# A change to a kernel

A Trainium2 kernel in raw Bass. Each change is traced through the code before it is run; then its result is given, and at the end why.

## The inputs

From the reference program:

~~~python
kernel_name = 'mk_macaron_d1_jaxref_r8_f149ac'
_drawn_inputs = setup_inputs
def setup_inputs(seed: int=0):
    np.random.seed(seed)
    _w = jnp.asarray
    def _L0_attn_setup():
        import jax, jax.numpy as jnp
        import numpy as np
        H = 512
        D = H // 4
        key = jax.random.key(seed)
        k1, k2, k3, k4, k5 = jax.random.split(key, 5)
        x = jax.random.normal(k1, (4, 512, H), dtype=jnp.float32)
        s_in = 1.0 / np.sqrt(H)
        Wqkv = jax.random.normal(k2, (H, 3 * D), dtype=jnp.float32) * s_in
        bqkv = jax.random.normal(k3, (3 * D,), dtype=jnp.float32) * 0.01
        Wo = jax.random.normal(k4, (D, H), dtype=jnp.float32) * (1.0 / np.sqrt(D))
        bo = jax.random.normal(k5, (H,), dtype=jnp.float32) * 0.01
        return {'x': x, 'Wqkv': Wqkv, 'bqkv': bqkv, 'Wo': Wo, 'bo': bo}
    _L0_attn_in = _L0_attn_setup()
    def _L0_ffn_setup():
        import jax, jax.numpy as jnp
        import numpy as np
        TOP_K = 2
        key = jax.random.key(seed)
        k0, k1, k2 = jax.random.split(key, 3)
        B, S, D, H, E = (4, 256, 512, 512, 8)
        sc = 1.0 / np.sqrt(D).astype(np.float32)
        x = jax.random.normal(k0, (B, S, D), dtype=jnp.float32)
        W_gate = jax.random.normal(k1, (D, E), dtype=jnp.float32) * sc
        b_gate = jnp.zeros((E,), dtype=jnp.float32)
        W_e = jax.random.normal(k2, (E, D, H), dtype=jnp.float32) * sc
        b_e = jnp.zeros((E, H), dtype=jnp.float32)
        return {'x': x, 'W_gate': W_gate, 'b_gate': b_gate, 'W_e': W_e, 'b_e': b_e}
    _L0_ffn_in = _L0_ffn_setup()
    _d = {'L0_attn_x': _L0_attn_in['x'], 'L0_attn_Wqkv': _L0_attn_in['Wqkv'], 'L0_attn_bqkv': _L0_attn_in['bqkv'], 'L0_attn_Wo': _L0_attn_in['Wo'], 'L0_attn_bo': _L0_attn_in['bo'], 'L0_ffn_W_gate': _L0_ffn_in['W_gate'], 'L0_ffn_b_gate': _L0_ffn_in['b_gate'], 'L0_ffn_W_e': _L0_ffn_in['W_e'], 'L0_ffn_b_e': _L0_ffn_in['b_e']}
    _x0 = _d['L0_attn_x']
    _d['L0_attn_x'] = jax.random.normal(jax.random.fold_in(jax.random.key(seed), 1), (4, 256, 512), dtype=_x0.dtype)
    del _x0
    return _d
def setup_inputs(seed=0):
    import zlib
    import numpy as np
    out = dict(_drawn_inputs(seed))
    spreads = {'L0_ffn_b_gate': (0.0, 0.1), 'L0_ffn_b_e': (0.0, 0.1)}
    factors = {'L0_attn_bqkv': 2.964, 'L0_attn_bo': 4.171}
    for name, (base, spread) in spreads.items():
        noise = np.random.default_rng([zlib.crc32(name.encode()), seed]).standard_normal(out[name].shape)
        drawn = base * np.exp(spread * noise) if base else spread * noise
        out[name] = jnp.asarray(drawn.astype(out[name].dtype))
    for name, factor in factors.items():
        out[name] = (out[name] * factor).astype(out[name].dtype)
    return out
~~~

## The kernel

This version passes the check below. Parts that the changes do not touch are left out, as marked.

~~~python
from contextlib import ExitStack
import concourse.bass as bass
from concourse import mybir
P = 128
ALU = mybir.AluOpType
ACT = mybir.ActivationFunctionType
F32 = mybir.dt.float32
F32R = mybir.dt.float32r
BF16 = mybir.dt.bfloat16
I32 = mybir.dt.int32
U32 = mybir.dt.uint32
AX_X = mybir.AxisListType.X
EPS = 1e-5
TOP_K = 2
def macaron_kernel(nc, x_in, w_qkv, b_qkv, w_o, b_o, w_gate, b_gate, w_e, b_e, out):
    B, S, H = x_in.shape
    E, _, HO = w_e.shape
    D = w_o.shape[0]
    T = B * S
    NT = T // P
    NC = H // P
    TB = S // P
    J = NT * TOP_K
    JB = TB * TOP_K
    NS = T * TOP_K // P + E - 1
    WE = NC * H
    SCALE = float(D) ** -0.5
    HALF_MEAN = 0.5 / TOP_K
    NO_PAIR = 2 * TOP_K * T
    assert S == 2 * P and D == P and HO == H and H == 512 and NT <= 8 and NT % 2 == 0
    assert T & (T - 1) == 0
    x_rows = x_in.rearrange("b s h -> (b s) h")
    out_rows = out.rearrange("b s h -> (b s) h")
    with ExitStack() as ctx:
        def sb(name, shape, dt=F32, at=ctx):
            return at.enter_context(nc.sbuf_tensor(name, shape, dt))
        def psum(name, shape):
            return ctx.enter_context(nc.psum_tensor(name, shape, F32))
        def sem(name):
            return ctx.enter_context(nc.semaphore(name))
        xn_dram = [nc.dram_tensor(f"xn_dram{f}", [T, H], F32, kind="Internal") for f in range(2)]
        z_dram = [nc.dram_tensor(f"z_dram{f}", [TOP_K * T, H], F32, kind="Internal") for f in range(2)]
        XN = 4
        XG = 4
        YB = 4
        ZB = 2
        ZT = 6
        MR = 8
# ... lines 49 to 65 left out
        neg_half = sb("neg_half", [P, TB])
        logit_t = sb("logit_t", [E, S])
        top = sb("top", [P, TB, 8])
        topi = sb("topi", [P, TB, 8], U32)
        topf = sb("topf", [P, TB, TOP_K])
        onehot = sb("onehot", [P, NT, TOP_K, E], BF16)
        ident = sb("ident", [P, P])
        before = sb("before", [P, P], BF16)
        ones = sb("ones", [P, P], BF16)
        ones_row = sb("ones_row", [1, P])
        iota_e = sb("iota_e", [P, E])
        iota_r = sb("iota_r", [P, P], BF16)
        iota_t = sb("iota_t", [P, NS])
        thresh = sb("thresh", [P, E, NT])
        place_id = sb("place_id", [P, 2, J])
        zeros_e = sb("zeros_e", [P, E])
        ntile = sb("ntile", [P, E])
        incl = sb("incl", [P, E])
        excl = sb("excl", [P, E])
        rank_f = sb("rank_f", [P, J])
        rank_u = sb("rank_u", [P, J], U32)
        slot_r = sb("slot_r", [P, J], U32)
        rank_t = sb("rank_t", [P, J], U32)
        start_t = sb("start_t", [P, J])
        slot_t = sb("slot_t", [P, J])
        place_lo = sb("place_lo", [P, NS])
        place = sb("place", [P, NS], U32)
        tok = sb("tok", [P, NS], U32)
        eid_f = sb("eid_f", [1, NS])
        eid = sb("eid", [1, NS], I32)
        nmax = sb("nmax", [P, TB])
        smax = sb("smax", [P, TB])
        psumrow = sb("psumrow", [P, TB])
        pinv = sb("pinv", [P, TB])
        with ExitStack() as shared:
            xn = sb("xn", [P, XN, H], at=shared)
            xt_gate = sb("xt_gate", [P, NC, S], at=shared)
            with ExitStack() as part:
                picked = sb("picked", [P, NT, TOP_K, E], at=part)
                row_hot = sb("row_hot", [P, J, P], BF16, at=part)
                mark = sb("mark", [P, 2, J, NS], BF16, at=part)
                above = sb("above", [P, E, NT], at=part)
                in_tile = sb("in_tile", [P, J, NS], at=part)
                passed = sb("passed", [1, NS, E], at=part)
                xn_more = sb("xn_more", [P, NT - XN, H], at=part)
            with ExitStack() as part:
                z_att = sb("z_att", [P, ZB, TOP_K, H], at=part)
                xt_att = sb("xt_att", [P, NC, S], at=part)
                qk = sb("qk", [P, 2, S], at=part)
                v_ring = [sb(f"v{i}", [P, TB, D], at=part) for i in range(2)]
                prob = sb("prob", [P, TB, S], at=part)
                pt = sb("pt", [P, TB, S], at=part)
                ot = prob[:, 0, :]
        with ExitStack() as shared:
            xg = sb("xg", [P, XG, H], at=shared)
            xt_hi = sb("xt_hi", [P, 2, H], F32R, at=shared)
            xt_lo = sb("xt_lo", [P, 2, H], F32R, at=shared)
            ypre = sb("ypre", [P, 2, H], at=shared)
            yrow = sb("yrow", [P, YB, H], at=shared)
        with ExitStack() as shared:
            z_end = sb("z_end", [P, ZT, TOP_K, H], at=shared)
        ZR = [z_att, z_end]
        tp_ps = [psum(f"tp_ps{i}", [P, 512]) for i in range(2)]
        y0_ps = psum("y0_ps", [P, 512])
        qk_ps = psum("qk_ps", [P, 512])
        v_ps = psum("v_ps", [P, 512])
        sp_ps = psum("sp_ps", [P, 512])
        g_ps = psum("g_ps", [P, 512])
        rk_ps = psum("rk_ps", [P, 512])
        y_ps = [y0_ps, qk_ps]
        be_ps = [y0_ps, qk_ps, v_ps, sp_ps]
        gate_ps = g_ps[0:E, 0:S]
        logit_ps = g_ps[:, S:S + TB * E].rearrange("p (t e) -> p t e", e=E)
        rank = rk_ps[:, 0:(NT + 1) * E].rearrange("p (t e) -> p t e", e=E)
        list_ps = g_ps[:, 0:2 * NS].rearrange("p (a t) -> p a t", a=2)
        CONSTS = 11
        ATT_LOADS = 5
        x_in_sem = [sem(f"x_loaded{b}") for b in range(B)]
        gate_in = sem("gate_weights_loaded")
        be_in = sem("be_loaded")
        raw_in = [sem(f"raw_loaded{n}") for n in range(2 * E)]
        att_in = sem("attention_weights_loaded")
        const_made = sem("const_made")
        const_step = sem("const_step")
        be_done = sem("be_done")
        be_copied = sem("be_copied")
        be_copied_act = sem("be_copied_act")
        hi_made = sem("hi_made")
# ... lines 154 to 167 left out
        rank_done = sem("rank_done")
        rank_read = sem("rank_read")
        mark_made = sem("mark_made")
# ... lines 171 to 199 left out
        def of(kind, b):
            return [(kind, i) for i in range(TB * b, TB * (b + 1))]
# ... lines 202 to 211 left out
        def xn_slot(n):
            return n if n < NT else n % XN
        def xn_at(n):
            s = xn_slot(n)
            return xn[:, s, :] if s < XN else xn_more[:, s - XN, :]
        def last_in_slot(n):
            return next((m for m in range(n - 1, -1, -1) if xn_slot(m) == xn_slot(n)), None)
        def stores_from(s, upto):
            return sum(1 for n in range(upto) if xn_slot(n) == s and norms[n][0] != "att")
        WARM_ATT = 12
        WARM = 20
        AHEAD = 5
        DVE_HALVES = [1, 3, 5, 11, 12, 13, 14, 15]
        POOL_HALVES = [n for n in range(2 * E) if n not in DVE_HALVES]
        BE_ACT = [E - 2, E - 1]
        def half(w, n):
            return w[:, n * (WE // 2):(n + 1) * (WE // 2)]
        def split_lo(eng, n, done):
            eng.wait_ge(hi_made, n + 1)
            eng.tensor_tensor(half(wlo, n), half(raw, n), half(whi, n).bitcast(F32),
                              ALU.subtract).then_inc(done, 1)
        HEAD, STEP = 2, 4
        LOOPS = (NS - 1 - HEAD) // STEP
        REST = HEAD + LOOPS * STEP
        def slot_uses(ring, s):
            return sum(1 for t in range(NS) if t % ring == s)
        block = ctx.enter_context(nc.Block())
        @block.sync
        def _(sp):
            for b in range(B):
                sp.dma_start(x[:, TB * b:TB * (b + 1), :],
                             x_rows[b * S:(b + 1) * S, :].rearrange("(t p) h -> p t h", p=P)
                             ).then_inc(x_in_sem[b], 16)
            for n in range(2 * E):
                if n >= AHEAD:
                    sp.wait_ge(hi_made, n - AHEAD + 1)
                rows = w_e[n // 2].rearrange("(c p) h -> p c h", p=P)
                sp.dma_start(half(raw, n).rearrange("p (c h) -> p c h", h=H),
                             rows[:, NC // 2 * (n % 2):NC // 2 * (n % 2 + 1), :]
                             ).then_inc(raw_in[n], 16)
            sp.dma_start(wqkv[:], w_qkv.rearrange("(c p) n -> p c n", p=P)).then_inc(att_in, 16)
            sp.dma_start(wo[:], w_o).then_inc(att_in, 16)
            def load_z(f, i):
                ring = (ZB, ZT)[f]
                if i == 0:
                    for s in range(YB):
                        sp.wait_ge(scattered[s], 16 * (f + 1) * slot_uses(YB, s))
                if i >= ring:
                    sp.wait_ge(x_ffn, f * NT + i - ring + 1)
                sp.dma_start(ZR[f][:, i % ring, :, :],
                             z_dram[f].rearrange("(k t p) h -> t p k h", k=TOP_K, p=P)[i]
                             ).then_inc(z_in[f][i % ring], 16)
            for i in range(NT):
                load_z(0, i)
            for i in range(min(ZT, NT)):
                load_z(1, i)
            for i in range(NT):
                sp.wait_ge(x_ffn, NT + i + 1)
                sp.dma_start(out_rows[i * P:(i + 1) * P, :], x[:, i, :]).then_inc(out_stored, 16)
                if i + ZT < NT:
                    load_z(1, i + ZT)
            sp.wait_ge(out_stored, 16 * NT)
        @block.gpsimd
        def _(pool):
            steps = [0]
            def link(ins):
                steps[0] += 1
                ins.then_inc(const_step, 1)
                pool.wait_ge(const_step, steps[0])
            pool.memset(ones_row[:], 1.0).then_inc(const_made, 1)
            link(pool.memset(ident[:], 0.0))
            pool.affine_select(out=ident[:], in_=ident[:], compare_op=ALU.not_equal, fill=1.0, base=0,
                               pattern=[[-1, P]], channel_multiplier=1).then_inc(const_made, 1)
            pool.memset(neg_half[:], -0.5).then_inc(const_made, 1)
            pool.iota(iota_e[:], pattern=[[1, E]], base=0, channel_multiplier=0,
                      allow_small_or_imprecise_dtypes=True).then_inc(const_made, 1)
            link(pool.memset(ones[:], 1.0))
            pool.affine_select(out=before[:], in_=ones[:], compare_op=ALU.is_gt, fill=0.0, base=0,
                               pattern=[[1, P]], channel_multiplier=-1).then_inc(const_made, 1)
            pool.iota(iota_r[:], pattern=[[1, P]], base=0, channel_multiplier=0,
                      allow_small_or_imprecise_dtypes=True).then_inc(const_made, 1)
            pool.iota(iota_t[:], pattern=[[1, NS]], base=0, channel_multiplier=0,
                      allow_small_or_imprecise_dtypes=True).then_inc(const_made, 1)
            pool.iota(thresh[:], pattern=[[0, E], [P, NT]], base=0, channel_multiplier=0,
                      allow_small_or_imprecise_dtypes=True).then_inc(const_made, 1)
            pool.iota(place_id[:, 0, :], pattern=[[0, J]], base=0, channel_multiplier=1,
                      allow_small_or_imprecise_dtypes=True).then_inc(const_made, 1)
            pool.iota(place_id[:, 1, :].rearrange("p (t k) -> p t k", k=TOP_K), pattern=[[P, NT], [T, TOP_K]],
                      base=-NO_PAIR, channel_multiplier=0,
                      allow_small_or_imprecise_dtypes=True).then_inc(const_made, 1)
            pool.memset(zeros_e[:], 0.0).then_inc(const_made, 1)
            def deviations(kind, b):
                n = norm_no[(kind, TB * b)]
                s = n % MR
                pool.wait_ge(var_made, n // TB + 1)
                if n >= MR:
                    pool.wait_ge(xn_made, n - MR + TB)
                pool.tensor_tensor(rstd[:, s:s + TB], var_eps[:, s:s + TB], neg_half[:], ALU.pow
                                   ).then_inc(rstd_made, 1)
            def gather(f, t):
                if t >= XG:
                    pool.wait_ge(tp_full, use_no[(f"exp{f}", t - XG)] + 1)
                pool.indirect_dma_start(
                    out=xg[:, t % XG, :], out_offset=None, in_=xn_dram[f][:, :],
                    in_offset=bass.IndirectOffsetOnAxis(ap=tok[:, t:t + 1], axis=0)
                ).then_inc(gathered[t % XG], 16)
            def scatter(f, t):
                pool.wait_ge(yrow_made, f * NS + t + 1)
                pool.indirect_dma_start(
                    out=z_dram[f][:, :], out_offset=bass.IndirectOffsetOnAxis(ap=place[:, t:t + 1], axis=0),
                    in_=yrow[:, t % YB, :], in_offset=None, bounds_check=TOP_K * T - 1, oob_is_err=False
                ).then_inc(scattered[t % YB], 16)
            def experts(f):
                pool.wait_ge(tok_made, f + 1)
                for s in range(NT):
                    pool.wait_ge(xn_stored[s], 16 * stores_from(s, len(norms) if f else NT))
                for t in range(XG):
                    gather(f, t)
                for t in range(NS):
                    if t + XG < NS:
                        gather(f, t + XG)
                    scatter(f, t)
            def sum_z(i):
                pool.wait_ge(z_in[0][i % ZB], 16 * (i // ZB + 1))
                z = ZR[0][:, i % ZB, :, :]
                pool.tensor_tensor(z[:, 0, :], z[:, 0, :], z[:, 1, :], ALU.add).then_inc(z_summed, 1)
            def add_bo(b):
                for i in range(TB * b, TB * (b + 1)):
                    pool.wait_ge(xn_made, norm_no[("att", i)] + 1)
                    pool.tensor_tensor(x[:, i, :], x[:, i, :], bo_bc[:], ALU.add).then_inc(bo_added, 1)
            def attention_input(b):
                for i in range(TB * b, TB * (b + 1)):
                    sum_z(i)
                deviations("att", b)
# ... lines 346 to 349 left out
            experts(0)
            pool.wait_ge(att_in, 16 * ATT_LOADS)
            attention_input(0)
            attention_input(1)
# ... lines 354 to 367 left out
        def _(act):
            act.dma_start(be_bc[0:1, :], b_e.rearrange("(a e) h -> a (e h)", a=1)).then_inc(be_in, 16)
            act.dma_start(wg[:], w_gate.rearrange("(c p) e -> p c e", p=P)).then_inc(gate_in, 16)
            act.dma_start(bg[:], b_gate.rearrange("(e a) -> e a", a=1),
                          allow_slow_non_contiguous=True).then_inc(gate_in, 16)
            def split_hi(n):
                act.wait_ge(raw_in[n], 16)
                act.activation(half(whi, n), half(raw, n), ACT.Copy).then_inc(hi_made, 1)
# ... lines 376 to 405 left out
            def experts(f):
                n0 = use_no[(f"exp{f}", 0)]
                def hi_rows(t, full, done):
                    act.wait_ge(tp_full, full)
                    if done is not None:
                        act.wait_ge(exp_done, done)
                    act.activation(xt_hi[:, t % 2, :], tp_ps[(n0 + t) % 2][:], ACT.Copy
                                   ).then_inc(tp_copied, 1)
                def relu(t, made, sent):
                    act.wait_ge(ypre_made, made)
                    if sent is not None:
                        act.wait_ge(scattered[t % YB], sent)
                    act.activation(yrow[:, t % YB, :], ypre[:, t % 2, :], ACT.Relu,
                                   scale=HALF_MEAN).then_inc(yrow_made, 1)
                def sent(t):
                    return 16 * (f * slot_uses(YB, t % YB) + t // YB)
                def tile(t):
                    if t + 1 < NS:
                        hi_rows(t + 1, n0 + t + 2, f * NS + t or None)
                    relu(t, f * NS + t + 1, sent(t) or None)
                hi_rows(0, n0 + 1, None)
                for t in range(HEAD + STEP):
                    tile(t)
                with act.Fori(1, LOOPS) as r:
                    for j in range(STEP):
                        t = HEAD + j
                        hi_rows(t + 1, r * STEP + (n0 + t + 2), r * STEP + (f * NS + t))
                        relu(t, r * STEP + (f * NS + t + 1), r * (16 * STEP // YB) + sent(t))
                for t in range(REST, NS):
                    tile(t)
# ... lines 436 to 465 left out
            act.dma_start(bqk[:], b_qkv[0:2 * D].rearrange("(j d) -> d j", j=2),
                          allow_slow_non_contiguous=True).then_inc(att_in, 16)
            act.dma_start(bv_bc[:], b_qkv[2 * D:3 * D].partition_broadcast(P)).then_inc(att_in, 16)
            act.dma_start(bo_bc[:], b_o.partition_broadcast(P)).then_inc(att_in, 16)
# ... lines 470 to 484 left out
                act.activation(pt[:].rearrange("p t s -> p (t s)"), sp_ps[:], ACT.Copy
                               ).then_inc(pt_copied, 1)
                act.wait_ge(ot_done, b + 1)
                act.activation(ot, sp_ps[:, 0:S], ACT.Copy).then_inc(ot_copied, 1)
                if b:
                    copy_gate(1, b - 1)
            copy_logits(1, B - 2)
            copy_gate(1, B - 1)
            copy_logits(1, B - 1)
            experts(1)
        @block.tensor
        def _(pe):
            def warm_up(n):
                for _ in range(n):
                    pe.matmul(rk_ps[:], ones[:], ones[:].unsqueeze(1).broadcast_to([P, 4, P]),
                              start=True, stop=True)
            def broadcast_be(e):
                if e >= len(be_ps):
                    pe.wait_ge(be_copied, e - len(be_ps) + 1)
                pe.matmul(be_ps[e % len(be_ps)][:], ones_row[:], be_bc[0:1, e * H:(e + 1) * H],
                          start=True, stop=True).then_inc(be_done, 1)
            def transpose_xn(kind, b):
                for i in range(TB * b, TB * (b + 1)):
                    n, m = use_no[(kind, i)], norm_no[(kind, i)]
                    pe.wait_ge(xn_made, m + 1)
                    if n >= 2:
                        if n - 2 in exp_uses:
                            pe.wait_ge(xt_made, exp_uses[n - 2] + 1)
                        else:
                            pe.wait_ge(tp_copied, n - 1)
                    for c in range(NC):
                        last = pe.transpose(tp_ps[n % 2][:, c * P:(c + 1) * P],
                                            xn_at(m)[:, c * P:(c + 1) * P], ident[:])
                    last.then_inc(tp_full, 1)
            exp_uses = {n: int(kind[-1]) * NS + t for n, (kind, t) in enumerate(uses) if kind[:3] == "exp"}
            def gate(f, b):
                pe.wait_ge(tp_copied, use_no[(f"g{f}", TB * (b + 1) - 1)] + 1)
                if f * B + b:
                    pe.wait_ge(logit_read, f * B + b)
                for c in range(NC):
                    last = pe.matmul(gate_ps, wg[:, c, :], xt_gate[:, c, :],
                                     start=(c == 0), stop=(c == NC - 1))
                last.then_inc(gate_done, 1)
            def transpose_logits(f, b):
                pe.wait_ge(gate_copied, f * B + b + 1)
                for i in range(TB):
                    last = pe.transpose(logit_ps[:, i, :], logit_t[:, i * P:(i + 1) * P], ident[0:E, 0:E])
                last.then_inc(logit_done, 1)
            def count(f, b):
                pe.wait_ge(onehot_made, f * B + b + 1)
                if b:
                    pe.wait_ge(rank_read, f * (B + 1) + b)
                elif f:
                    pe.wait_ge(rank_read, B + 1)
                for i in range(TB * b, TB * (b + 1)):
                    for k in range(TOP_K):
                        pe.matmul(rank[:, i, :], before[:], onehot[:, i, k, :],
                                  start=(i == 0 and k == 0), stop=False, skip_group_check=True)
                        rest = onehot[:, i, k, :].unsqueeze(1).broadcast_to([P, NT - i, E])
                        last = pe.matmul(rank[:, i + 1:NT + 1, :], ones[:], rest,
                                         start=False, stop=(i == NT - 1 and k == TOP_K - 1),
                                         skip_group_check=True)
                last.then_inc(rank_done, 1)
            def token_list(f):
                for j in range(J):
                    if j % (J // 2) == 0:
                        pe.wait_ge(mark_made, 2 * f + j // (J // 2) + 1)
                    if j % JB == 0:
                        pe.wait_ge(row_hot_made, (f * J + j) // JB + 1)
                    last = pe.matmul(list_ps, row_hot[:, j, :], mark[:, :, j, :],
                                     start=(j == 0), stop=(j == J - 1))
                last.then_inc(list_done, 1)
                warm_up(WARM)
            def experts(f):
                n0 = use_no[(f"exp{f}", 0)]
                def transposes(t, landed, free_sem, free):
                    pe.wait_ge(gathered[t % XG], landed)
                    pe.wait_ge(free_sem, free)
                    for c in range(NC):
                        last = pe.transpose(tp_ps[(n0 + t) % 2][:, c * P:(c + 1) * P],
                                            xg[:, t % XG, c * P:(c + 1) * P], ident[:])
                    last.then_inc(tp_full, 1)
                def product(t, tile_no, made, read):
                    e = pe.value_load(eid[0:1, bass.ds(tile_no, 1)], min_val=0, max_val=E - 1)
                    pe.wait_ge(xt_made, made)
                    if read is not None:
                        pe.wait_ge(ypre_made, read)
                    n = 0
                    for rows, w in ((xt_hi, whi), (xt_hi, wlo), (xt_lo, whi)):
                        for c in range(NC):
                            last = pe.matmul(y_ps[t % 2][:], rows[:, t % 2, c * P:(c + 1) * P],
                                             w[:, bass.ds(e * WE + c * H, H)],
                                             start=(n == 0), stop=(n == 3 * NC - 1))
                            n += 1
                    last.then_inc(exp_done, 1)
                def landed(t):
                    return 16 * (f * slot_uses(XG, t % XG) + t // XG + 1)
                def tile(t):
                    if t + 1 < NS:
                        if t:
                            transposes(t + 1, landed(t + 1), xt_made, f * NS + t)
                        else:
                            transposes(t + 1, landed(t + 1), tp_copied, n0)
                    product(t, t, f * NS + t + 1, f * NS + t - 1 if f or t >= 2 else None)
                transposes(0, landed(0), tp_copied, n0 - 1)
                pe.wait_ge(eid_made, f + 1)
                if f == 0:
                    pe.wait_ge(lo_made_dve, len(DVE_HALVES))
                    pe.wait_ge(lo_made_pool, len(POOL_HALVES))
                    pe.wait_ge(be_copied, E - len(BE_ACT))
                    pe.wait_ge(be_copied_act, len(BE_ACT))
                for t in range(HEAD):
                    tile(t)
                with pe.Fori(0, LOOPS) as r:
                    for j in range(STEP):
                        t = HEAD + j
                        transposes(t + 1, r * (16 * STEP // XG) + landed(t + 1), xt_made,
                                   r * STEP + (f * NS + t))
                        product(t, r * STEP + t, r * STEP + (f * NS + t + 1), r * STEP + (f * NS + t - 1))
                for t in range(REST, NS):
                    tile(t)
            def project_qk(b):
                pe.wait_ge(tp_copied, use_no[("att", TB * (b + 1) - 1)] + 1)
                if b:
                    pe.wait_ge(qk_copied, 2 * b)
                else:
                    pe.wait_ge(ypre_made, NS)
                if b >= 2:
                    pe.wait_ge(x_att, TB * (b - 1))
                for j in range(2):
                    for c in range(NC):
                        last = pe.matmul(qk_ps[:, j * S:(j + 1) * S], wqkv[:, c, j * D:(j + 1) * D],
                                         xt_att[:, c, :], start=(c == 0), stop=(c == NC - 1))
                last.then_inc(qk_done, 1)
            def project_v(b):
                if b:
                    pe.wait_ge(v_made, b)
                for i in range(TB):
                    for c in range(NC):
                        last = pe.matmul(v_ps[:, i * D:(i + 1) * D], xt_att[:, c, i * P:(i + 1) * P],
                                         wqkv[:, c, 2 * D:3 * D], start=(c == 0), stop=(c == NC - 1))
                last.then_inc(v_done, 1)
            def scores(b):
                pe.wait_ge(qk_copied, 2 * (b + 1))
                if b:
                    pe.wait_ge(ot_copied, b)
                for q in range(TB):
                    last = pe.matmul(sp_ps[:, q * S:(q + 1) * S], qk[:, 0, q * P:(q + 1) * P],
                                     qk[:, 1, :], start=True, stop=True)
                last.then_inc(score_done, 1)
            def transpose_prob(b):
                pe.wait_ge(prob_made, TB * (b + 1))
                for k in range(TB):
                    for q in range(TB):
                        last = pe.transpose(sp_ps[:, k * S + q * P:k * S + (q + 1) * P],
                                            prob[:, q, k * P:(k + 1) * P], ident[:])
                last.then_inc(pt_done, 1)
            def mix_v(b):
                pe.wait_ge(pt_copied, b + 1)
                pe.wait_ge(v_made, b + 1)
                for k in range(TB):
                    last = pe.matmul(sp_ps[:, 0:S], v_ring[b % 2][:, k, :], pt[:, k, :],
                                     start=(k == 0), stop=(k == TB - 1))
                last.then_inc(ot_done, 1)
            def project_out(b):
                pe.wait_ge(ot_copied, b + 1)
# ... lines 651 to 653 left out
                for q in range(TB):
                    pe.matmul(y_ps[q][:], ot[:, q * P:(q + 1) * P], wo[:], start=True, stop=True
                              ).then_inc(wo_done, 1)
            pe.wait_ge(const_made, CONSTS)
            warm_up(6)
            pe.wait_ge(be_in, 16)
# ... lines 660 to 670 left out
                if b:
                    count(0, b - 1)
            broadcast_be(biases.pop(0))
            transpose_logits(0, B - 1)
            count(0, B - 1)
            broadcast_be(biases.pop(0))
            token_list(0)
            experts(0)
            pe.wait_ge(z_in[0][0], 16)
            warm_up(WARM_ATT)
            pe.wait_ge(att_in, 16 * ATT_LOADS)
            transpose_xn("att", 0)
            project_qk(0)
            project_v(0)
            for b in range(B):
                if b + 1 < B:
                    transpose_xn("att", b + 1)
                scores(b)
                if b >= 2:
                    gate(1, b - 2)
                if b + 1 < B:
                    project_qk(b + 1)
                if b >= 2:
                    transpose_logits(1, b - 2)
                transpose_prob(b)
                if b + 1 < B:
                    project_v(b + 1)
                mix_v(b)
                if b:
                    transpose_xn("g1", b - 1)
                project_out(b)
                if b >= 2:
                    count(1, b - 2)
            gate(1, B - 2)
            transpose_logits(1, B - 2)
            transpose_xn("g1", B - 1)
            count(1, B - 2)
            gate(1, B - 1)
            transpose_logits(1, B - 1)
            count(1, B - 1)
            token_list(1)
            experts(1)
        @block.vector
        def _(dve):
            steps = [0]
            def step(ins):
                steps[0] += 1
                ins.then_inc(dve_step, 1)
                return steps[0]
            def link(ins):
                dve.wait_ge(dve_step, step(ins))
            def copy_be(e):
                dve.wait_ge(be_done, e + 1)
                dve.tensor_copy(be_bc[:, e * H:(e + 1) * H], be_ps[e % len(be_ps)][:]).then_inc(be_copied, 1)
            def moments(kind, b):
                n = norm_no[(kind, TB * b)]
                s = n % MR
                read = [step(dve.bn_stats(stats[:, s + i, :], x[:, TB * b + i, :])) for i in range(TB)]
                for i in range(TB):
                    dve.wait_ge(dve_step, read[i])
                    last = step(dve.bn_aggr(mv[:, s + i, :], stats[:, s + i, :]))
                dve.wait_ge(dve_step, last)
                if n >= MR:
                    dve.wait_ge(rstd_made, (n - MR) // TB + 1)
                dve.tensor_scalar(var_eps[:, s:s + TB], mv[:, s:s + TB, 1], EPS, None,
                                  ALU.add).then_inc(var_made, 1)
            def normalise(kind, b):
                for i in range(TB * b, TB * (b + 1)):
                    n = norm_no[(kind, i)]
                    s = n % MR
                    if last_in_slot(n) is not None:
                        dve.wait_ge(tp_full, use_no[norms[last_in_slot(n)]] + 1)
                        if stores_from(xn_slot(n), n):
                            dve.wait_ge(xn_stored[xn_slot(n)], 16 * stores_from(xn_slot(n), n))
                    dve.wait_ge(rstd_made, n // TB + 1)
                    dve.tensor_scalar(xn_at(n), x[:, i, :], mv[:, s, 0:1], rstd[:, s:s + 1],
                                      ALU.subtract, ALU.mult).then_inc(xn_made, 1)
            def choose(f, b):
                m = f * B + b
                dve.wait_ge(logit_done, m + 1)
                tops = [step(dve.max(top[:, i, :], logit_ps[:, i, :])) for i in range(TB)]
                for i in range(TB):
                    dve.wait_ge(dve_step, tops[i])
                    last = dve.max_index(topi[:, i, :], top[:, i, :], logit_ps[:, i, :])
                    if i + 1 < TB:
                        step(last)
                last.then_inc(logit_read, 1)
                dve.wait_ge(logit_read, m + 1)
                link(dve.tensor_copy(topf[:], topi[:, :, 0:TOP_K]))
                dve.tensor_tensor(onehot[:, TB * b:TB * (b + 1), :, :],
                                  iota_e[:].unsqueeze(1).unsqueeze(1).broadcast_to([P, TB, TOP_K, E]),
                                  topf[:].unsqueeze(3).broadcast_to([P, TB, TOP_K, E]),
                                  ALU.is_equal).then_inc(onehot_made, 1)
            def pair_columns(b):
                return slice(JB * b, JB * (b + 1))
            def pick_rank(f, b):
                tiles = slice(TB * b, TB * (b + 1))
                dve.wait_ge(rank_done, f * B + b + 1)
                dve.tensor_tensor(picked[:, tiles], onehot[:, tiles],
                                  rank[:, tiles, :].unsqueeze(2).broadcast_to([P, TB, TOP_K, E]),
                                  ALU.mult).then_inc(rank_read, 1)
            def sum_rank(b):
                tiles = slice(TB * b, TB * (b + 1))
                return dve.tensor_reduce(rank_f[:, pair_columns(b)],
                                         picked[:, tiles].rearrange("p t k e -> p (t k) e"), AX_X, ALU.add)
            def rank_to_int(b):
                return dve.tensor_copy(rank_u[:, pair_columns(b)], rank_f[:, pair_columns(b)])
            def rank_row(b):
                return dve.tensor_single_scalar(slot_r[:, pair_columns(b)], rank_u[:, pair_columns(b)],
                                                P - 1, ALU.bitwise_and)
# ... lines 781 to 783 left out
            def split_rank(f, b):
                pick_rank(f, b)
                dve.wait_ge(rank_read, f * (B + 1) + b + 1)
                link(sum_rank(b))
                link(rank_to_int(b))
                rank_row(b).then_inc(row_made, 1)
                step(rank_tile(b))
            def row_hots(f, b):
                dve.wait_ge(row_made, f * B + b + 1)
                dve.tensor_tensor(row_hot[:, pair_columns(b), :],
                                  iota_r[:].unsqueeze(1).broadcast_to([P, JB, P]),
                                  slot_r[:, pair_columns(b)].unsqueeze(2).broadcast_to([P, JB, P]),
                                  ALU.is_equal).then_inc(row_hot_made, 1)
            def route(f, halves_left):
                pick_rank(f, B - 1)
                dve.tensor_tensor(above[:], rank[:, NT, :].unsqueeze(2).broadcast_to([P, E, NT]),
                                  thresh[:], ALU.is_gt).then_inc(rank_read, 1)
                dve.wait_ge(rank_read, (f + 1) * (B + 1))
                rank_step = step(sum_rank(B - 1))
                tile_step = step(dve.tensor_reduce(ntile[:], above[:], AX_X, ALU.add))
                dve.wait_ge(dve_step, rank_step)
                rank_step = step(rank_to_int(B - 1))
                dve.wait_ge(dve_step, tile_step)
                tile_step = step(dve.tensor_tensor_scan(incl[:], ntile[:], zeros_e[:], 0.0, ALU.add, ALU.add))
                dve.wait_ge(dve_step, rank_step)
                rank_row(B - 1).then_inc(row_made, 1)
                dve.wait_ge(dve_step, tile_step)
                tile_step = step(dve.tensor_tensor(excl[:], incl[:], ntile[:], ALU.subtract))
                rank_step = step(rank_tile(B - 1))
                dve.wait_ge(dve_step, tile_step)
                link(dve.tensor_tensor(picked[:], onehot[:], excl[:].unsqueeze(1).unsqueeze(1)
                                       .broadcast_to([P, NT, TOP_K, E]), ALU.mult))
                link(dve.tensor_reduce(start_t[:], picked[:].rearrange("p t k e -> p (t k) e"), AX_X, ALU.add))
                link(dve.tensor_tensor(slot_t[:], start_t[:], rank_t[:], ALU.add))
                link(dve.tensor_tensor(in_tile[:], iota_t[:].unsqueeze(1).broadcast_to([P, J, NS]),
                                       slot_t[:].unsqueeze(2).broadcast_to([P, J, NS]), ALU.is_equal))
                for h in range(2):
                    js = slice(J // 2 * h, J // 2 * (h + 1))
                    dve.tensor_tensor(mark[:, :, js, :],
                                      in_tile[:, js, :].unsqueeze(1).broadcast_to([P, 2, J // 2, NS]),
                                      place_id[:, :, js].unsqueeze(3).broadcast_to([P, 2, J // 2, NS]),
                                      ALU.mult).then_inc(mark_made, 1)
                    if h == 0:
                        row_hots(f, B - 1)
                link(dve.tensor_tensor(passed[:], iota_t[0:1, :].unsqueeze(2).broadcast_to([1, NS, E]),
                                       incl[0:1, :].unsqueeze(1).broadcast_to([1, NS, E]), ALU.is_ge))
                link(dve.tensor_reduce(eid_f[:], passed[:], AX_X, ALU.add))
                dve.tensor_scalar(eid[:], eid_f[:], float(E - 1), None, ALU.min).then_inc(eid_made, 1)
                dve.wait_ge(list_done, f + 1)
                link(dve.tensor_scalar(place_lo[:], list_ps[:, 0, :], float(NO_PAIR), None, ALU.add))
                link(dve.tensor_tensor(place[:], list_ps[:, 1, :], place_lo[:], ALU.add))
                dve.tensor_single_scalar(tok[:], place[:], T - 1, ALU.bitwise_and).then_inc(tok_made, 1)
                for n in halves_left:
                    split_lo(dve, n, lo_made_dve)
            def experts(f):
                n0 = use_no[(f"exp{f}", 0)]
                def lo_rows(t, copied):
                    dve.wait_ge(tp_copied, copied)
                    dve.tensor_tensor(xt_lo[:, t % 2, :], tp_ps[(n0 + t) % 2][:],
                                      xt_hi[:, t % 2, :].bitcast(F32), ALU.subtract).then_inc(xt_made, 1)
                def bias(t, tile_no, done, used):
                    e = dve.value_load(eid[0:1, bass.ds(tile_no, 1)], min_val=0, max_val=E - 1)
                    dve.wait_ge(exp_done, done)
                    if used is not None:
                        dve.wait_ge(yrow_made, used)
                    dve.tensor_tensor(ypre[:, t % 2, :], y_ps[t % 2][:],
                                      be_bc[:, bass.ds(e * H, H)], ALU.add).then_inc(ypre_made, 1)
                def tile(t):
                    if t + 1 < NS:
                        lo_rows(t + 1, n0 + t + 2)
                    bias(t, t, f * NS + t + 1, f * NS + t - 1 if f or t >= 2 else None)
                dve.wait_ge(eid_made, f + 1)
                lo_rows(0, n0 + 1)
                for t in range(HEAD):
                    tile(t)
                with dve.Fori(0, LOOPS) as r:
                    for j in range(STEP):
                        t = HEAD + j
                        lo_rows(t + 1, r * STEP + (n0 + t + 2))
                        bias(t, r * STEP + t, r * STEP + (f * NS + t + 1), r * STEP + (f * NS + t - 1))
                for t in range(REST, NS):
                    tile(t)
            def add_z(f, i):
                if f == 0:
                    dve.wait_ge(z_summed, i + 1)
                    z = ZR[0][:, i % ZB, 0, :]
                    dve.tensor_tensor(x[:, i, :], x[:, i, :], z, ALU.add).then_inc(x_ffn, 1)
                else:
                    dve.wait_ge(z_in[1][i % ZT], 16 * (i // ZT + 1))
                    link(dve.tensor_tensor(x[:, i, :], x[:, i, :], ZR[1][:, i % ZT, 0, :], ALU.add))
                    dve.tensor_tensor(x[:, i, :], x[:, i, :], ZR[1][:, i % ZT, 1, :], ALU.add
                                      ).then_inc(x_ffn, 1)
            def add_z_batch(b):
                for i in range(TB * b, TB * (b + 1)):
                    add_z(0, i)
                dve.wait_ge(x_ffn, TB * (b + 1))
            def add_bv(b):
                dve.wait_ge(v_done, b + 1)
                if b >= 2:
                    dve.wait_ge(ot_done, b - 1)
                dve.tensor_tensor(v_ring[b % 2][:], v_ps[:, 0:TB * D].rearrange("p (t d) -> p t d", t=TB),
                                  bv_bc[:].unsqueeze(1).broadcast_to([P, TB, D]), ALU.add
                                  ).then_inc(v_made, 1)
# ... lines 887 to 893 left out
            for _ in range(2):
                copy_be(biases.pop(0))
            dve.wait_ge(const_made, CONSTS)
            todo = list(DVE_HALVES)
            for b in range(B):
                copy_be(biases.pop(0))
                if b:
                    split_rank(0, b - 1)
                choose(0, b)
                if b + 1 < B:
                    split_lo(dve, todo.pop(0), lo_made_dve)
                if b:
                    row_hots(0, b - 1)
            route(0, todo)
            experts(0)
            for b in range(2):
                add_z_batch(b)
                moments("att", b)
                normalise("att", b)
            dve.wait_ge(att_in, 16 * ATT_LOADS)
            add_bv(0)
            for b in range(B):
                dve.wait_ge(score_done, b + 1)
                if b:
                    dve.wait_ge(prob_made, TB * b)
                link(dve.tensor_reduce(smax[:], sp_ps[:].rearrange("p (q k) -> p q k", q=TB), AX_X, ALU.max))
                dve.tensor_scalar(nmax[:], smax[:], -SCALE, None, ALU.mult).then_inc(nmax_made, 1)
                if b:
                    dve.wait_ge(x_att, TB * b)
                    moments("g1", b - 1)
                if b + 2 < B:
                    add_z_batch(b + 2)
                if b:
                    normalise("g1", b - 1)
# ... lines 928 to 938 left out
                dve.wait_ge(prob_made, TB * (b + 1))
                link(dve.reciprocal(pinv[:], psumrow[:]))
                for q in range(TB):
                    i = TB * b + q
                    dve.wait_ge(bo_added, i + 1)
                    dve.wait_ge(wo_done, i + 1)
                    dve.scalar_tensor_tensor(out=x[:, i, :], in0=y_ps[q][:], scalar=pinv[:, q:q + 1],
                                             in1=x[:, i, :], op0=ALU.mult, op1=ALU.add).then_inc(x_att, 1)
            dve.wait_ge(x_att, TB * B)
            moments("g1", B - 1)
            normalise("g1", B - 1)
            choose(1, B - 2)
            split_rank(1, B - 3)
            row_hots(1, B - 3)
            split_rank(1, B - 2)
            choose(1, B - 1)
            row_hots(1, B - 2)
            route(1, [])
            experts(1)
            for i in range(NT):
                add_z(1, i)
_INS = ['L0_attn_x', 'L0_attn_Wqkv', 'L0_attn_bqkv', 'L0_attn_Wo', 'L0_attn_bo',
        'L0_ffn_W_gate', 'L0_ffn_b_gate', 'L0_ffn_W_e', 'L0_ffn_b_e']
def kernel(**inputs):
    import numpy as _np
    import concourse.bacc as _bacc
    from concourse import mybir as _mybir
    from concourse.bass_utils import run_bass_kernel_spmd as _run
    nc = _bacc.Bacc("TRN2", target_bir_lowering=False, num_devices=1)
    arrays, args = {}, []
    for name in _INS:
        a = _np.ascontiguousarray(inputs[name])
        arrays[f"in_{name}_dram"] = a
        args.append(nc.dram_tensor(f"in_{name}_dram", a.shape, _mybir.dt.from_np(a.dtype),
                                   kind="ExternalInput").ap())
    out = nc.dram_tensor("out_0_dram", inputs['L0_attn_x'].shape, _mybir.dt.float32,
# ... lines 975 to 979 left out
~~~

## The check

Each version is built for the chip and then run in the instruction-level simulator with its race detector on. The run must end, and the outputs must be finite and agree with the reference within bounds. A version can fail by a data race, a semaphore race, a deadlock, NaN or inf, wrong values, a read of memory that it has not written, or a refusal by the build. The simulator fills memory that was never written with NaN and refuses most reads of bytes that still belong to an earlier tile. The race detector takes semaphore waits and drains, with what follows from them, as order. Queue order serves between TensorE's matmuls and transposes, except in the row-tile case below; on another engine it does not order a compute instruction's write after an earlier compute instruction's read, whatever the distance. It also counts as data races, when nothing orders them, two engines on one PSUM bank and 32-partition quadrant, reads included; two matmuls from different row tiles of one tiling mode into one bank and quadrant; and two Pool instructions in which different Q7 cores both read or both write the same 16 partitions, the cores being counted from each operand's start partition. A wait on an engine's compute instruction covers its earlier compute instructions. Most reads of SBUF or PSUM bytes last written under another tensor's name are refused, padding included.

## Change 1, to the kernel above

~~~diff
--- before.py
+++ after.py
@@ -23,12 +23,14 @@
     J = NT * TOP_K
     JB = TB * TOP_K
     NS = T * TOP_K // P + E - 1
+    NL = NS + NS % 2
     WE = NC * H
     SCALE = float(D) ** -0.5
     HALF_MEAN = 0.5 / TOP_K
-    NO_PAIR = 2 * TOP_K * T
+    NO_PAIR = TOP_K * T
     assert S == 2 * P and D == P and HO == H and H == 512 and NT <= 8 and NT % 2 == 0
     assert T & (T - 1) == 0
+    assert NO_PAIR <= 2 ** 11
     x_rows = x_in.rearrange("b s h -> (b s) h")
     out_rows = out.rearrange("b s h -> (b s) h")
     with ExitStack() as ctx:
@@ -75,9 +77,9 @@
         ones_row = sb("ones_row", [1, P])
         iota_e = sb("iota_e", [P, E])
         iota_r = sb("iota_r", [P, P], BF16)
-        iota_t = sb("iota_t", [P, NS])
+        iota_t = sb("iota_t", [P, NL])
         thresh = sb("thresh", [P, E, NT])
-        place_id = sb("place_id", [P, 2, J])
+        place_id = sb("place_id", [P, J])
         zeros_e = sb("zeros_e", [P, E])
         ntile = sb("ntile", [P, E])
         incl = sb("incl", [P, E])
@@ -88,7 +90,6 @@
         rank_t = sb("rank_t", [P, J], U32)
         start_t = sb("start_t", [P, J])
         slot_t = sb("slot_t", [P, J])
-        place_lo = sb("place_lo", [P, NS])
         place = sb("place", [P, NS], U32)
         tok = sb("tok", [P, NS], U32)
         eid_f = sb("eid_f", [1, NS])
@@ -101,11 +102,12 @@
             xn = sb("xn", [P, XN, H], at=shared)
             xt_gate = sb("xt_gate", [P, NC, S], at=shared)
             with ExitStack() as part:
+                row_hot = sb("row_hot", [P, J, P], F32R, at=part)
                 picked = sb("picked", [P, NT, TOP_K, E], at=part)
-                row_hot = sb("row_hot", [P, J, P], BF16, at=part)
-                mark = sb("mark", [P, 2, J, NS], BF16, at=part)
                 above = sb("above", [P, E, NT], at=part)
-                in_tile = sb("in_tile", [P, J, NS], at=part)
+                with ExitStack() as step_one:
+                    in_tile = sb("in_tile", [P, J, NL], at=step_one)
+                mark = sb("mark", [P, J, NL], F32R, at=part)
                 passed = sb("passed", [1, NS, E], at=part)
                 xn_more = sb("xn_more", [P, NT - XN, H], at=part)
             with ExitStack() as part:
@@ -137,8 +139,8 @@
         gate_ps = g_ps[0:E, 0:S]
         logit_ps = g_ps[:, S:S + TB * E].rearrange("p (t e) -> p t e", e=E)
         rank = rk_ps[:, 0:(NT + 1) * E].rearrange("p (t e) -> p t e", e=E)
-        list_ps = g_ps[:, 0:2 * NS].rearrange("p (a t) -> p a t", a=2)
-        CONSTS = 11
+        list_ps = g_ps[:, 0:NL]
+        CONSTS = 10
         ATT_LOADS = 5
         x_in_sem = [sem(f"x_loaded{b}") for b in range(B)]
         gate_in = sem("gate_weights_loaded")
@@ -290,14 +292,12 @@
                                pattern=[[1, P]], channel_multiplier=-1).then_inc(const_made, 1)
             pool.iota(iota_r[:], pattern=[[1, P]], base=0, channel_multiplier=0,
                       allow_small_or_imprecise_dtypes=True).then_inc(const_made, 1)
-            pool.iota(iota_t[:], pattern=[[1, NS]], base=0, channel_multiplier=0,
+            pool.iota(iota_t[:], pattern=[[1, NL]], base=0, channel_multiplier=0,
                       allow_small_or_imprecise_dtypes=True).then_inc(const_made, 1)
             pool.iota(thresh[:], pattern=[[0, E], [P, NT]], base=0, channel_multiplier=0,
                       allow_small_or_imprecise_dtypes=True).then_inc(const_made, 1)
-            pool.iota(place_id[:, 0, :], pattern=[[0, J]], base=0, channel_multiplier=1,
-                      allow_small_or_imprecise_dtypes=True).then_inc(const_made, 1)
-            pool.iota(place_id[:, 1, :].rearrange("p (t k) -> p t k", k=TOP_K), pattern=[[P, NT], [T, TOP_K]],
-                      base=-NO_PAIR, channel_multiplier=0,
+            pool.iota(place_id[:].rearrange("p (t k) -> p t k", k=TOP_K), pattern=[[P, NT], [T, TOP_K]],
+                      base=-NO_PAIR, channel_multiplier=1,
                       allow_small_or_imprecise_dtypes=True).then_inc(const_made, 1)
             pool.memset(zeros_e[:], 0.0).then_inc(const_made, 1)
             def deviations(kind, b):
@@ -546,12 +546,11 @@
                                          skip_group_check=True)
                 last.then_inc(rank_done, 1)
             def token_list(f):
+                pe.wait_ge(mark_made, f + 1)
                 for j in range(J):
-                    if j % (J // 2) == 0:
-                        pe.wait_ge(mark_made, 2 * f + j // (J // 2) + 1)
                     if j % JB == 0:
                         pe.wait_ge(row_hot_made, (f * J + j) // JB + 1)
-                    last = pe.matmul(list_ps, row_hot[:, j, :], mark[:, :, j, :],
+                    last = pe.matmul(list_ps, row_hot[:, j, :], mark[:, j, :],
                                      start=(j == 0), stop=(j == J - 1))
                 last.then_inc(list_done, 1)
                 warm_up(WARM)
@@ -680,6 +679,7 @@
             warm_up(WARM_ATT)
             pe.wait_ge(att_in, 16 * ATT_LOADS)
             transpose_xn("att", 0)
+            warm_up(2)
             project_qk(0)
             project_v(0)
             for b in range(B):
@@ -703,6 +703,7 @@
                     count(1, b - 2)
             gate(1, B - 2)
             transpose_logits(1, B - 2)
+            warm_up(3)
             transpose_xn("g1", B - 1)
             count(1, B - 2)
             gate(1, B - 1)
@@ -815,23 +816,17 @@
                                        .broadcast_to([P, NT, TOP_K, E]), ALU.mult))
                 link(dve.tensor_reduce(start_t[:], picked[:].rearrange("p t k e -> p (t k) e"), AX_X, ALU.add))
                 link(dve.tensor_tensor(slot_t[:], start_t[:], rank_t[:], ALU.add))
-                link(dve.tensor_tensor(in_tile[:], iota_t[:].unsqueeze(1).broadcast_to([P, J, NS]),
-                                       slot_t[:].unsqueeze(2).broadcast_to([P, J, NS]), ALU.is_equal))
-                for h in range(2):
-                    js = slice(J // 2 * h, J // 2 * (h + 1))
-                    dve.tensor_tensor(mark[:, :, js, :],
-                                      in_tile[:, js, :].unsqueeze(1).broadcast_to([P, 2, J // 2, NS]),
-                                      place_id[:, :, js].unsqueeze(3).broadcast_to([P, 2, J // 2, NS]),
-                                      ALU.mult).then_inc(mark_made, 1)
-                    if h == 0:
-                        row_hots(f, B - 1)
-                link(dve.tensor_tensor(passed[:], iota_t[0:1, :].unsqueeze(2).broadcast_to([1, NS, E]),
+                link(dve.tensor_tensor(in_tile[:], iota_t[:].unsqueeze(1).broadcast_to([P, J, NL]),
+                                       slot_t[:].unsqueeze(2).broadcast_to([P, J, NL]), ALU.is_equal))
+                dve.tensor_tensor(mark[:], in_tile[:], place_id[:].unsqueeze(2).broadcast_to([P, J, NL]),
+                                  ALU.mult).then_inc(mark_made, 1)
+                row_hots(f, B - 1)
+                link(dve.tensor_tensor(passed[:], iota_t[0:1, 0:NS].unsqueeze(2).broadcast_to([1, NS, E]),
                                        incl[0:1, :].unsqueeze(1).broadcast_to([1, NS, E]), ALU.is_ge))
                 link(dve.tensor_reduce(eid_f[:], passed[:], AX_X, ALU.add))
                 dve.tensor_scalar(eid[:], eid_f[:], float(E - 1), None, ALU.min).then_inc(eid_made, 1)
                 dve.wait_ge(list_done, f + 1)
-                link(dve.tensor_scalar(place_lo[:], list_ps[:, 0, :], float(NO_PAIR), None, ALU.add))
-                link(dve.tensor_tensor(place[:], list_ps[:, 1, :], place_lo[:], ALU.add))
+                link(dve.tensor_scalar(place[:], list_ps[:, 0:NS], float(NO_PAIR), None, ALU.add))
                 dve.tensor_single_scalar(tok[:], place[:], T - 1, ALU.bitwise_and).then_inc(tok_made, 1)
                 for n in halves_left:
                     split_lo(dve, n, lo_made_dve)
@@ -906,10 +901,12 @@
                     row_hots(0, b - 1)
             route(0, todo)
             experts(0)
-            for b in range(2):
-                add_z_batch(b)
-                moments("att", b)
-                normalise("att", b)
+            add_z_batch(0)
+            moments("att", 0)
+            normalise("att", 0)
+            add_z_batch(1)
+            moments("att", 1)
+            normalise("att", 1)
             dve.wait_ge(att_in, 16 * ATT_LOADS)
             add_bv(0)
             for b in range(B):
@@ -951,8 +948,8 @@
             split_rank(1, B - 3)
             row_hots(1, B - 3)
             split_rank(1, B - 2)
+            row_hots(1, B - 2)
             choose(1, B - 1)
-            row_hots(1, B - 2)
             route(1, [])
             experts(1)
             for i in range(NT):
~~~

### Trace

1. The diff in order.
   - Sizes: NL = 24 (NS = 23), and NO_PAIR goes from 4096 to 2048.
   - Constants: `iota_t` is [P,24], `place_id` is [P,16], and `place_lo` is gone.
   - SBUF overlay: `row_hot` comes first and is F32R. `in_tile` sits in its own ExitStack, and `mark` (F32R, [P,16,24]) follows it.
   - `list_ps` is g_ps columns 0:24. CONSTS goes from 11 to 10, with one Pool iota in place of two.
   - `token_list`: one `mark_made` wait per layer.
   - PE: `warm_up(2)` after `transpose_xn("att", 0)`, and `warm_up(3)` after `transpose_logits(1, B - 2)`.
   - `route`: one mark multiply and a shorter place computation.
   - The DVE loop over two batches is unrolled, and `row_hots(1, B - 2)` moves before `choose(1, B - 1)`.

2. Constants. The increments on `const_made` are ones_row, ident, neg_half, iota_e, before, iota_r, iota_t, thresh, place_id, zeros_e. That is 10, equal to CONSTS.

3. Is the list arithmetic still exact? `place_id` = p + 128·i + 1024·k − 2048, from −2048 to −1, at most 11 significant bits, which is what the assert bounds. The Trainium skill does not say how many mantissa bits float32r keeps. The kernel relies on F32R for its hi parts, with separate lo remainders. Each list entry is one product plus zeros. An empty row gives 0 + 2048 = 2048, above `bounds_check` 2047, so its scatter is dropped. Its `tok` is 2048 & 1023 = 0, a valid row. The logic holds if the format keeps 11 bits, as the assert intends.

4. Are the operands legal? `row_hot` and `mark` are both written by DVE as F32R, as `xt_lo` is, and both matmul operands share that dtype. The moving run is 24 contiguous elements. The output is 24 fp32 columns of one bank. `place` is written as U32 from a PSUM input, as before.

5. Overlay of `in_tile` and `mark`. Both are 16·24·4 = 1536 bytes at the same address. `link` closes the `in_tile` write before the multiply reads it, and the multiply writes each element where it read it. PE then reads bytes last written as `mark`. In layer 1 the new `in_tile` write follows `dve.wait_ge(list_done, 1)` from layer 0, which covers PE's reads of `mark`. No stale name is read.

6. Overlay against the attention buffers. New offsets in the part: row_hot 0..8192, picked 8192..8704, above ..8960, in_tile/mark ..10496, passed ..11232, xn_more ..19424. The attention part is 20480 bytes, so the maximum does not grow. `row_hot` now covers `z_att`, and `picked` through `passed` lie in `xt_att` (8192..12288).
   Could `pick_rank(1, 0)` overwrite `xt_att` while PE reads it? It waits for `rank_done` 5, from `count(1, 0)`, which PE issues at b = 2 after `project_v(3)`, the last reader. Since matmuls complete in program order, that is covered.
   Could `row_hots(1, 0)` overwrite live `z_att`? It too follows `rank_done` 5. The last `z_att` reads are in `add_z_batch(3)` at b = 1, which ends by waiting `x_ffn` 8. That is ordered as well.

7. Overlay against the expert buffers. `xt_lo` and `ypre` cover `row_hot`; DVE writes them after `list_done`. `yrow` covers `picked`, `mark`, `passed` and part of `xn_more`; ACT writes it after `ypre_made`, which follows all of `route`, and after the gathers that Pool issues behind its `xn_stored` waits. `z_end` is loaded only after every scatter.

8. Mark and token list. `mark_made` is incremented once per route, and PE waits for 1, then 2. Rows of `row_hot`: j = 0, 4, 8, 12 wait for 1, 2, 3, 4 in layer 0 and 5..8 in layer 1. The moved `row_hots(1, 2)` waits for `row_made` 7, incremented by `split_rank(1, 2)` just before it. The counts match.

9. `warm_up(2)`. It writes `rk_ps[:]`, whose columns 0:72 are `rank`. It runs after `experts(0)`, whose `eid_made` and ypre chain follow every layer-0 read of `rank`, and `count(1, 0)` later begins with start=True. Nothing live is there.

10. `warm_up(3)`. What is live in `rk_ps` at this point? PE runs `count(1, 0)` at b = 2 and `count(1, 1)` at b = 3, inside the loop. Then come `gate(1, 2)`, `transpose_logits(1, 2)`, `warm_up(3)`, `transpose_xn("g1", 3)`, `count(1, 2)`. So the warm-up falls in the middle of the layer-1 accumulation group, which has one start (i = 0, k = 0) and its stop at i = 7.

11. Does anything order it against the DVE read of `rank`? After its loop DVE runs `choose(1, 2)`, which waits for `logit_done` 7, and then `split_rank(1, 1)`. That one's `pick_rank` waits for `rank_done` 6 and reads `rank[:, 2:4, :]` from rk_ps. `logit_done` 7 is incremented by the transposes immediately before the warm-up, so this DVE read starts only after PE is free to run on. `warm_up` itself has no wait. The guard for this read is `pe.wait_ge(rank_read, f * (B + 1) + b)`, for b = 2 the value 7, and it stands inside `count(1, 2)`, after the warm-up. The last such wait passed is in `count(1, 1)`, for `rank_read` 6, covering only `pick_rank(1, 0)`. `gate(1, 2)` waits for `logit_read` 6, which is `choose(1, 1)`, ahead of `split_rank(1, 1)`. The three warm-up matmuls and the DVE read therefore touch the same bank, quadrants and bytes with no order between them. The Trainium skill's PSUM page calls a TensorE write beside a VectorE read of one bank and quadrant a collision.

12. The values are lost too. Each warm-up matmul has start=True over 512 columns of all 128 partitions, leaving 128.0 everywhere. `count(1, 2)` starts at i = 4 with start=False and adds to 128.0 instead of the counts of tiles 0..3. `rank[:, NT, :]` no longer counts the first four tiles per expert, so layer-1 ranks and tile counts come out wrong.

13. The left-out lines of the DVE loop cannot supply the missing wait, since both the PE sequence after its loop and the DVE sequence after its own are printed.

14. Weighing. The overlay, constants, counts and list arithmetic show no break. `warm_up(3)` brings two faults: an unordered PE write against `pick_rank(1, 1)`, present on every schedule and met at once, and overwritten rank sums. The race detector should report the first on the rk_ps bank before the comparison is reached.

Verdict before the run: it fails with a data race (chance of passing: 3 in 100).

### Result

The version failed with a data race.

~~~text
PsumBankConflict: PSUM bank conflict (core 0): DVE READ(rk_ps) and the earlier PE WRITE(rk_ps) both use PSUM bank 7, partitions 0-31, and nothing orders them: the earlier instruction is PE instruction #717 and engine DVE is only synchronized with PE instructions through #714.
Prior Instruction I-1976 :  PE Matmult out=[dt.float32@rk_ps_set:[[512, 128], [1, 512]]] in=[dt.bfloat16@ones_set:[[128, 128], [0, 4], [1, 128]], dt.bfloat16@ones_set:[[128, 128], [1, 128]]] start_tensor_calc=True stop_tensor_calc=True tile_size=(128, 128) tile_position=(0, 0) 
Current Instruction I-3189 : DVE TensorTensor wait:S[rank_done]>=6 out=[dt.float32@picked_set+32:[[128, 128], [1, 32]]] in=[dt.bfloat16@onehot_set+32:[[128, 128], [1, 32]], dt.float32@rk_ps_set+16:[[512, 128], [8, 2], [0, 2], [1, 8]]] op=AluOpType.mult  update:S[rank_read]++1
~~~

## Trying a fix

Step 11 found this: PE Matmult I-1976 (#717) belongs to `warm_up(3)` and writes rk_ps, while DVE I-3189 is `pick_rank(1, 1)`, waiting for rank_done 6 and covered only through #714. Step 12 adds the overwritten sums. The warm-up needs an idle bank: v_ps, released through `v_made`.

~~~diff
--- before.py
+++ after.py
@@ -495,7 +495,7 @@
         @block.tensor
         def _(pe):
-            def warm_up(n):
+            def warm_up(n, into=rk_ps):
                 for _ in range(n):
-                    pe.matmul(rk_ps[:], ones[:], ones[:].unsqueeze(1).broadcast_to([P, 4, P]),
+                    pe.matmul(into[:], ones[:], ones[:].unsqueeze(1).broadcast_to([P, 4, P]),
                               start=True, stop=True)
             def broadcast_be(e):
@@ -704,5 +704,5 @@
             gate(1, B - 2)
             transpose_logits(1, B - 2)
-            warm_up(3)
+            warm_up(3, v_ps)
             transpose_xn("g1", B - 1)
             count(1, B - 2)
~~~

`mix_v(3)` makes PE wait for `v_made` 4, so `add_bv(3)`, the last printed reader of v_ps, has finished, and layer-1 experts use other banks. The rank group stays intact. Semaphore counts and space do not change. The remaining risks are an unordered left-out reader of v_ps, which is unlikely, and a fault the race hid, such as F32R precision or the new overlay; both weigh little. Chance of passing: 90 in 100.

The patched version passed the check.

The patched version passed, which confirms that the added warm-up caused the race and that no second fault was left behind it for the check to find; it was not run on a chip. The patch cures the fault: the warm-up stays in place, no wait is added, and nothing of the change is given up. The judgement that no left-out reader of `v_ps` is unordered against the warm-up was a guess, and the passing run agrees with it.

## Why change 1 failed

The deciding rule comes from the check and from the Trainium skill's PSUM page: two engines on one bank and 32-partition quadrant need an order between them, reads included. Before the change, no TensorE write to `rk_ps` stood between `count(1, 1)` and the `rank_read` wait in `count(1, 2)`, and that wait protected the read. On a chip such an overlap raises `PSUM_COLLISION`, and the sums are lost even without overlap.

The trace in hindsight. The forecast before the first run was right. Steps 10 to 12 decided it and hold: the warm-up stands inside the open accumulation group, and the wait for `rank_read` 7 comes only afterwards.

The second fault, the overwritten rank sums, never reached a comparison of outputs; the patched version lacks it, since its warm-up writes `v_ps`. That version keeps the new list arithmetic and overlay, and its outputs agree with the reference, so the 11-bit assumption of step 3 was good enough in the simulator. For the chip it stays open.

To carry over. When dummy matmuls are added to keep TensorE busy, check at each call site that the quadrants of the scratch bank that they write hold no open accumulation group and no result still to be read, and that other engines' accesses to those quadrants, before and after, are ordered against the dummy matmuls.
